# A change to a kernel

A Trainium2 kernel in raw Bass. Each change is traced through the code before it is run; then its result is given, and at the end why.

## The inputs

From the reference program:

~~~python
kernel_name = 'mk_xattn_ffn_d1_seqx_r4_d366f7'
~~~

The reference program's inputs, by name, type and shape:

~~~text
x: float32 [2, 1024, 256]
ctx_1024: float32 [2, 77, 256]
L0_xattn_ln_m_g: float32 [256]
L0_xattn_ln_m_b: float32 [256]
L0_xattn_ln_l_g: float32 [256]
L0_xattn_ln_l_b: float32 [256]
L0_xattn_Wq: float32 [256, 1024]
L0_xattn_Wkv: float32 [256, 2048]
L0_xattn_Wout: float32 [1024, 256]
L0_ffn_group_centroids: float32 [8, 256]
L0_ffn_expert_centroids: float32 [32, 256]
L0_ffn_bias: float32 [32]
L0_ffn_wg: float32 [32, 256, 512]
L0_ffn_wu: float32 [32, 256, 512]
L0_ffn_wd: float32 [32, 512, 256]
L0_ffn_sg: float32 [256, 512]
L0_ffn_su: float32 [256, 512]
L0_ffn_sd: float32 [512, 256]
~~~

## The kernel

This version passes the check below. Parts that the changes do not touch are left out, as marked.

~~~python
from contextlib import ExitStack
import concourse.bass as bass
from concourse import mybir
F32 = mybir.dt.float32
F32R = mybir.dt.float32r
I32 = mybir.dt.int32
U32 = mybir.dt.uint32
ALU = mybir.AluOpType
ACT = mybir.ActivationFunctionType
AX = mybir.AxisListType
P = 128
class Chain:
    def __init__(self, eng, sem):
        self.eng, self.sem, self.n = eng, sem, 0
    def done(self, ins):
        self.n += 1
        ins.then_inc(self.sem, 1)
    def wait(self):
        self.eng.wait_ge(self.sem, self.n)
QUADS = 4
KEY_TILES = 9
TURNS = 8
TURNS_B = TURNS // 2
GROUPS = 4
GT = 4
LAST_D = QUADS - 1
LAST_T = TURNS - 1
FILLS = 5
SCATTERS = GT * 4
WPIECES = 3
HIDS = 4
KEY_PIECES = 3
def turn_slots():
    slots = []
    for d in range(QUADS):
        n, ahead = (d + 1) % QUADS, -int(d == LAST_D)
        prev, behind = (d - 1) % QUADS, int(d == 0)
        pp = n // 2
        project = n % 2 == 0
        def nxt(*ev):
            return ev, ahead
        def own(*ev):
            return ev, 0
        def old(*ev):
            return ev, behind
        def values(make, block, kts):
            return [make("av", block, kt) for kt in kts]
        def project_q():
            return [nxt("q", pp, n % 2), nxt("hi", "q", pp, n % 2, (0, 1))]
        def project_k(i):
            return [nxt("k", pp, i), nxt("hi", "k", pp, i, (0, 1))]
        q_again, q_low = nxt("hi", "q", pp, n % 2, (2, 3)), nxt("lo", "q", pp, n % 2)
        k_low = [nxt("lo", "k", pp, i) for i in range(3)]
        first_values = values(own, d, (0, 1, 2))
        more_values = values(own, d, (3, 4, 5))
        last_values = values(old, prev, (6, 7, 8))
        own_max = [own("max", d, 1, i) for i in range(4)]
        next_max = [nxt("max", n, 0, i) for i in range(4)]
        out = [old("out", prev, i) for i in range(2)]
        after = {(0, 8): [own("row", d, 1), old("sum", prev)],
                 (1, 1): [],
                 (1, 2): [old("norm", prev), next_max[0]],
                 (1, 3): first_values + [next_max[1]]}
        if project:
            after[0, 0] = [own_max[0]] + project_k(0) + [own_max[1], k_low[0]]
            after[0, 2] = project_k(2) + [own_max[2], k_low[2]]
            after[0, 3] = project_k(1) + [k_low[1]]
            after[0, 5] = project_q() + [q_again] + last_values + [q_low, own_max[3]]
            after[1, 4] = [out[0], next_max[2]]
            after[1, 5] = [nxt("v", pp, 0), next_max[3]]
            after[1, 6] = more_values + [nxt("row", n, 0), out[1]]
            after[1, 7] = [nxt("v", pp, 1)]
            after[1, 8] = [nxt("v", pp, 2)]
        else:
            after[0, 0] = [own_max[0]] + project_q() + [own_max[1]]
            after[0, 3] = [own_max[2]]
            after[0, 5] = [q_again] + last_values + [q_low, own_max[3]]
            after[1, 4] = [out[0], next_max[2]]
            after[1, 6] = [out[1], next_max[3]] + more_values + [nxt("row", n, 0)]
        if d == 0:
            after[1, 1] = [own("w", 1)] + after[1, 1]
        if d == 2:
            after[1, 1] = [(("w", 0), -1)] + after[1, 1]
        for h in range(2):
            for kt in range(KEY_TILES):
                slots.append([own("st", d, h, kt)] + ([own("add", d, h, kt)] if kt else []) + after.get((h, kt), []))
    return slots
def extra_events():
    extra = {}
    def put(block, h, kt, place, *events):
        extra.setdefault((block // QUADS, block % QUADS, h, kt), []).extend((place, ev) for ev in events)
    def a(block, *events):
        put(block, 1, 3, "mid", *events)
    def b(block, *events):
        put(block, 1, 6, "row", *events)
    def c(block, *events):
        put(block, 0, 5, "end", *events)
    def d(block, *events):
        put(block, 1, 8, "end", *events)
    def ring(block, *events):
        put(block, 1, 0, "end", *events)
    def ring_early(block, *events):
        put(block, 0, 2, "end", *events)
    for j in range(FILLS):
        put(1 + j, 0, 6, "end", ("fill", j))
    a(0, ("cenn",))
    for i in range(4):
        a(6 + 2 * i, ("zs", i))
        ring(7 + 2 * i, ("zt", i))
        a(7 + 2 * i, ("ze", i))
        d(7 + 2 * i, ("zl", i))
    a(16, ("stat_a", 0))
    b(16, ("stat_b", 0))
    a(17, ("stat_a", 1))
    b(17, ("stat_b", 1))
    put(17, 1, 7, "end", ("root", 0), ("root", 1))
    a(18, ("norm_a", 0))
    b(18, ("norm_b", 0))
    d(18, ("norm_c", 0))
    ring(19, ("turned", 0, 0))
    a(19, ("low", 0, 0))
    b(19, ("norm_a", 1))
    d(19, ("norm_b", 1))
    ring_early(20, ("turned", 0, 1))
    c(20, ("low", 0, 1))
    ring(20, ("score", 0))
    a(20, ("scored", 0), ("top", 0))
    b(20, ("mask_a", 0))
    d(20, ("mask_b", 0))
    a(21, ("best_a", 0))
    b(21, ("best_b", 0))
    d(21, ("norm_c", 1))
    put(22, 0, 4, "end", ("gexp", 0))
    c(22, ("hot_a", 0))
    a(22, ("hot_b", 0))
    b(22, ("hot_c", 0))
    d(22, ("gates", 0))
    ring(23, ("pos", 0))
    a(23, ("places_a", 0))
    b(23, ("places_b", 0))
    ring_early(24, ("turned", 1, 0))
    c(24, ("low", 1, 0))
    ring(24, ("turned", 1, 1))
    a(24, ("low", 1, 1))
    ring(25, ("score", 1))
    a(25, ("scored", 1), ("top", 1))
    b(25, ("mask_a", 1))
    d(25, ("mask_b", 1))
    c(26, ("best_a", 1))
    a(26, ("best_b", 1), ("hot_a", 1))
    b(26, ("hot_b", 1))
    d(26, ("hot_c", 1))
    put(26, 1, 4, "end", ("gexp", 1))
    ring(27, ("pos", 1))
    a(27, ("places_a", 1))
    b(27, ("gates", 1))
    d(27, ("places_b", 1))
    spots = [(0, 2), (0, 7), (1, 2), (1, 7)]
    for i in range(SCATTERS):
        put(24 + i // 4, *spots[i % 4], "end", ("scat", 0, i))
        put(28 + i // 4, *spots[i % 4], "end", ("scat", 1, i))
    put(30, 0, 6, "end", ("wload", 0))
    put(30, 1, 3, "end", ("ws", 0))
    d(30, ("wl", 0))
    put(31, 0, 0, "end", ("wload", 1))
    put(31, 0, 5, "end", ("ws", 1))
    put(31, 1, 1, "end", ("wl", 1))
    put(31, 1, 5, "end", ("stat_a", 2))
    put(31, 1, 6, "end", ("stat_b", 2), ("wload", 2))
    put(31, 1, 8, "end", ("root", 2))
    return extra
def whole_plan():
    before = [("w", 0), ("kv", 0), ("zn",), ("k", 0, 0), ("hi", "k", 0, 0, (0, 1)), ("q", 0, 0), ("kv", 1),
              ("lo", "k", 0, 0), ("hi", "q", 0, 0, (0, 1)), ("hi", "q", 0, 0, (2, 3)), ("zc",), ("k", 0, 2),
              ("lo", "q", 0, 0), ("hi", "k", 0, 2, (0, 1)), ("k", 0, 1), ("lo", "k", 0, 2), ("bstat", 0),
              ("hi", "k", 0, 1, (0, 1)), ("bstat", 1), ("lo", "k", 0, 1), ("max", 0, 0, 0), ("v", 0, 0),
              ("max", 0, 0, 1), ("v", 0, 1), ("max", 0, 0, 2), ("v", 0, 2), ("max", 0, 0, 3), ("row", 0, 0)]
    plan = [(ev, 0) for ev in before]
    slots, extra = turn_slots(), extra_events()
    ahead = [ev for slot in slots for ev, back in slot if back == -1]
    assert set(ahead) <= set(before), set(ahead) - set(before)
    for T in range(TURNS):
        for slot in slots:
            more = extra.get((T,) + slot[0][0][1:], [])
            for n, (ev, back) in enumerate(slot):
                place = "row" if ev[0] == "row" else "mid" if n == len(slot) - 1 else None
                plan += [(new, T) for at, new in more if at == place]
                late = (ev, T - back) == (("out", LAST_D - 1, 1), LAST_T)
                if 0 <= T - back < TURNS and not late:
                    plan.append((ev, T - back))
                    if (ev, T - back) == (("out", LAST_D - 1, 0), LAST_T):
                        plan.append((("out", LAST_D - 1, 1), LAST_T))
                elif T == 0 and ev[0] == "out":
                    plan.append((("cen", ev[2]), 0))
            plan += [(new, T) for at, new in more if at == "end"]
    end = [ev for slot in slots for ev, back in slot if back == 1]
    assert [ev[0] for ev in end] == ["av"] * 3 + ["sum", "norm", "out", "out"]
    scats = [[("scat", g, i) for i in range(SCATTERS)] for g in range(GROUPS)]
    av, total, norm, outs = end[:3], end[3], end[4], end[5:]
    def hidden(c, ht):
        return [("up", c, ht), ("silu", c, ht)] + ([("high", c, ht - 1)] if ht else []) + \
               [("hid", c, ht)] + ([("lowh", c, ht - 1)] if ht else [])
    def last(c):
        return [("high", c, HIDS - 1), ("lowh", c, HIDS - 1), ("down", c), ("accout", c)]
    tail = av + [("up", 0, 0), ("norm_a", 2), ("norm_b", 2), total, ("silu", 0, 0), ("hid", 0, 0), ("up", 0, 1),
                 ("turned", 2, 0), ("turned", 2, 1), norm, ("silu", 0, 1), ("low", 2, 0), ("low", 2, 1), ("norm_c", 2),
                 ("hid", 0, 1), ("up", 0, 2), ("score", 2)] + outs
    tail += [("silu", 0, 2), ("high", 0, 0), ("lowh", 0, 0), ("scored", 2), ("hid", 0, 2), ("ws", 2), ("wl", 2),
             ("stat_a", 3), ("stat_b", 3), ("up", 0, 3), ("root", 3), ("high", 0, 1), ("lowh", 0, 1), ("top", 2),
             ("silu", 0, 3), ("high", 0, 2), ("lowh", 0, 2), ("hid", 0, 3), ("mask_a", 2), ("mask_b", 2),
             ("high", 0, 3), ("lowh", 0, 3), ("best_a", 2), ("best_b", 2), ("down", 0), ("accout", 0), ("up", 1, 0),
             ("norm_a", 3), ("norm_b", 3), ("silu", 1, 0), ("hid", 1, 0), ("turned", 3, 0), ("turned", 3, 1),
             ("hot_a", 2), ("up", 1, 1), ("hot_b", 2), ("hot_c", 2), ("low", 3, 0), ("low", 3, 1), ("gexp", 2),
             ("norm_c", 3), ("silu", 1, 1), ("high", 1, 0), ("hid", 1, 1), ("lowh", 1, 0), ("score", 3), ("pos", 2),
             ("up", 1, 2), ("gates", 2), ("places_a", 2), ("places_b", 2)] + scats[2]
    tail += [("silu", 1, 2), ("high", 1, 1), ("hid", 1, 2), ("lowh", 1, 1), ("up", 1, 3), ("scored", 3), ("top", 3),
             ("silu", 1, 3), ("high", 1, 2), ("hid", 1, 3), ("lowh", 1, 2), ("mask_a", 3), ("mask_b", 3),
             ("best_a", 3), ("best_b", 3)] + last(1) + [("hot_a", 3), ("hot_b", 3), ("hot_c", 3), ("gexp", 3)]
    tail += hidden(2, 0) + hidden(2, 1) + [("pos", 3), ("gates", 3), ("places_a", 3), ("places_b", 3)] + scats[3]
    tail += hidden(2, 2) + hidden(2, 3) + last(2)
    for ht in range(HIDS):
        tail += hidden(3, ht) + ([("ws1", ht)] if ht < WPIECES else [])
    tail += last(3)[:-1] + [("feed",), ("erow", 0), ("erow", 1)] + last(3)[-1:]
    return plan + [(ev, LAST_T) for ev in tail]
ROUTE_KINDS = ("turned", "score", "pos")
JOB_KINDS = ("k", "q", "v", "row", "sum", "out", "cen", "zt", "erow") + ROUTE_KINDS
def xattn_moe(nc, x, ctx_in, ln_m_g, ln_m_b, ln_l_g, ln_l_b, Wq, Wkv, Wout, group_c, expert_c, e_bias,
              wg, wu, wd, sg, su, sd, out):
    B, S, D = x.shape
    CT = ctx_in.shape[1]
    INNER = Wq.shape[1]
    DH = 64
    H = INNER // DH
    HP = H // 2
    DT = D // P
    QT_N = S // P
    NT = B * QT_N
    NTOK = B * S
    KEYS = S + CT
    KT_N = QT_N + 1
    G, E = group_c.shape[0], expert_c.shape[0]
    TOPG, TOPK = G // 2, 4
    PER_G = E // G
    HID = wg.shape[2]
    HT = HID // P
    CAP = max(1, int(NTOK / E * TOPK * 1.25))
    CAP_TILES = [(c, min(P, CAP - c)) for c in range(0, CAP, P)]
    CTL = len(CAP_TILES)
    SLOTS = E * CAP
    RW = D + 16
    TOK, GATES, IDS = D, D + 1, D + 1 + TOPK
    EPS = 1e-5
    GE = G + E
    FP = 64
    FJ = CAP // FP
    GTOK = GT * P
    PLAN = whole_plan()
    SCORES = [ev for ev, T in PLAN if ev[0] == "st" and T == 0]
    JOB, HI_N = {}, {}
    ROUTE_RING = 1 << 20
    jobs, route_jobs = 0, 0
    for ev, T in PLAN:
        if ev[0] in ROUTE_KINDS and ev[1] >= GROUPS // 2:
            JOB[ev, T] = ROUTE_RING + route_jobs
            route_jobs += 1
        elif ev[0] in JOB_KINDS:
            JOB[ev, T] = jobs
            jobs += 1
        if ev[0] == "down":
            for i in range(4):
                JOB["y", ev[1], i] = jobs
                jobs += 1
        if ev[0] == "hi" and ev[4][-1] == (1 if ev[1] == "k" else 3):
            HI_N[ev[1:4], T] = len(HI_N) + 1
    TURNED_IN = [T for ev, T in PLAN if ev[0] == "turned" and ev[2] == DT - 1]
    J_EXPERT = JOB[("erow", 0), LAST_T]
    assert J_EXPERT % 2 == 0 and jobs == J_EXPERT + DT
    assert DT == 2 and KT_N == KEY_TILES and TOPG == TOPK and B == 2 and TURNS == HP and HT == HIDS
    assert FJ == FILLS and FJ * FP == CAP and NT == GROUPS * GT
    NCHUNK = NTOK // 512
    O_T = QUADS
    MAX_T = O_T * 8
    PIECE = -(-(KEYS - 1) // KEY_PIECES) // 2 * 2
    PIECE_W = KEYS - (KEY_PIECES - 1) * PIECE
    assert PIECE_W >= PIECE and PIECE_W % 2 == 1 and PIECE_W < 512
    ST_T = O_T * 2 * KT_N
    ADD_T = O_T * 2 * (KT_N - 1)
    xslots = nc.dram_tensor("x_slots", [SLOTS + NTOK * TOPK, RW], F32, kind="Internal").ap()
    acc = nc.dram_tensor("acc_rows", [NTOK + CAP, D], F32, kind="Internal").ap()
    acc_halves = acc.rearrange("t (h d) -> (t h) d", h=2)
    assert CAP_TILES[-1][1] * 2 == P and D == 2 * P
    with ExitStack() as stack:
        def sb(name, shape, dt=F32):
            return stack.enter_context(nc.sbuf_tensor(name, shape, dt))
        def sem(name):
            return stack.enter_context(nc.semaphore(name))
        x_sb = sb("x_sb", [P, NT, D])
        spare = sb("spare", [P, 2 * 512])
        ctx_sb = spare[0:CT, 0:B * D].rearrange("p (t d) -> p t d", t=B)
        kvT = sb("kvT", [P, DT, B * KEYS])
        wout_sb = sb("wout_sb", [P, HP, D])
        ident4 = sb("ident4", [P, 4, P], F32R)
        mask4 = sb("mask4", [P, 4, P])
        W = DT * HID
        R_KV = 2 * DT * B * KEYS
        R_PAIR = 4 * (KEYS + 1)
        R_REST = 2 * R_PAIR + 4 * S + 2 * DT * 2 * P + 2 * P
        arena_r = sb("arena_r", [P, R_KV + R_REST], F32R)
        R_VALS = 2 * KT_N * 512
        arena = sb("arena", [P, R_VALS + 2 * KT_N * P + DT * 3 * P + 6 * 512])
        def carver(mem, start=0):
            at = [start]
            def carve(words, pattern=None, **dims):
                at[0] += words
                part = mem[:, at[0] - words:at[0]]
                return part.rearrange(pattern, **dims) if pattern else part
            return carve
        carve = carver(arena_r)
        kvT_hi, kvT_lo = (carve(DT * B * KEYS, "p (k n) -> p k n", k=DT) for _ in range(2))
        k1, k2 = [], []
        for _ in range(2):
            k1.append([carve(KEYS + 1) for _ in range(2)])
            k2.append([carve(KEYS + 1) for _ in range(2)])
        q1, q2 = ([carve(S) for _ in range(2)] for _ in range(2))
        w_hi, w_lo = (carve(DT * 2 * P, "p (k c n) -> p k c n", k=DT, c=2) for _ in range(2))
        neg = [carve(P) for _ in range(2)]
        carve = carver(arena)
        probsT = carve(2 * KT_N * 512, "p (a k n) -> p a k n", a=2, k=KT_N)
        vals = carve(2 * KT_N * P, "p (b k n) -> p b k n", b=2, k=KT_N)
        w_hp = carve(DT * 3 * P, "p (k c n) -> p k c n", k=DT, c=3)
        oT, rinv = (carve(512) for _ in range(2))
        R_SUM = R_VALS + 2 * KT_N * P + DT * 3 * P + 2 * 512
        rowsum = carve(4 * 512, "p (a h n) -> p a h n", a=2, h=2)
        z_sb = arena[:, 6144:6144 + QT_N * D].rearrange("p (t d) -> p t d", t=QT_N)
        zc_sb = arena[0:CT, 0:B * D].rearrange("p (t d) -> p t d", t=B)
        at_pair = [R_KV, R_KV + R_PAIR]
        over_kv = [i * B * KEYS for i in range(2 * DT)]
        at_hi = [[at_pair[0], at_pair[0] + W, at_pair[1]], [at_pair[1] + 2 * W, over_kv[0], over_kv[1]]]
        at_lo = [[at_pair[0] + 2 * W, at_pair[0] + 3 * W, at_pair[1] + W], [at_pair[1] + 3 * W, over_kv[2], over_kv[3]]]
        assert 4 * W <= R_PAIR and W <= S
        ws_hi, ws_lo = ([[arena_r[:, lo:lo + W] for lo in slot] for slot in at] for at in (at_hi, at_lo))
        carve = carver(arena_r, R_KV + 2 * R_PAIR)
        hid_hi, hid_lo = (carve(HT * 512, "p (k n) -> p k n", k=HT) for _ in range(2))
        xe_hi, xe_lo = (carve(DT * CAP, "p (k n) -> p k n", k=DT) for _ in range(2))
        assert 2 * HT * 512 == 4 * S and 2 * DT * CAP <= 2 * DT * 2 * P + 2 * P
        carve = carver(arena)
        w_raw = [carve(3 * W) for _ in range(2)]
        xg, y_sb = ([carve(CTL * n, "p (c n) -> p c n", c=CTL) for _ in range(2)] for n in (RW, D))
        silu = [carve(512) for _ in range(2)]
        assert 6 * W + 2 * CTL * (RW + D) + 2 * 512 <= R_VALS + KT_N * P
        shared_raw = [arena[:, R_VALS:R_VALS + W]]
        at_hid = [R_VALS + 2 * KT_N * P, R_VALS + KT_N * P, R_VALS + KT_N * P + 512, R_SUM]
        hid32 = [arena[:, lo:lo + 512] for lo in at_hid]
        hT_hi, hT_lo = kvT_hi[:, :, 0:NTOK], kvT_lo[:, :, 0:NTOK]
        def gate_up(pieces, i):
            return pieces[i].rearrange("p (k n) -> p k n", k=DT)
        def down_of(piece):
            return piece.rearrange("p (k n) -> p k n", k=HT)
        h_row = [kvT[:, g % 2, g // 2 * KEYS:g // 2 * KEYS + GT * RW].rearrange("p (t d) -> p t d", t=GT)
                 for g in range(GROUPS)]
        hT = [(kvT[:, 0, 0:DT * GTOK] if g == GROUPS - 1 else spare[:, 0:DT * GTOK])
              .rearrange("p (k n) -> p k n", k=DT) for g in range(GROUPS)]
        onehot, picked = ([hT[g][:, i, :].rearrange("p (t k e) -> p t k e", t=GT, k=TOPK) for g in range(GROUPS)]
                          for i in range(2))
        assert GT * RW <= KEYS and DT * GTOK <= KEYS and GTOK == GT * TOPK * E
        def h_tile(t):
            return h_row[t // GT][:, t % GT, 0:D]
        route = sb("route", [P, GT * (GE + 3 * E + G)])
        carve = carver(route)
        sc = carve(GT * GE, "p (t g) -> p t g", t=GT)
        masked, chosen, before = (carve(GT * E, "p (t e) -> p t e", t=GT) for _ in range(3))
        gmask = carve(GT * G, "p (t g) -> p t g", t=GT)
        fill = route[0:FP, 0:2 * RW].rearrange("p (j d) -> p j d", j=2)
        z_two = route[:, 0:2 * D].rearrange("p (t d) -> p t d", t=2)
        ident = sb("ident", [P, P])
        lower = sb("lower", [P, P])
        ones = sb("ones", [P, P])
        gb = sb("gb", [P, 4, DT])
        eps = sb("eps", [P, 1])
        bias_bc = sb("bias_bc", [P, E])
        cen = spare[0:GE, B * D:B * D + D]
        cstat = sb("cstat", [GE, 4])
        cT = sb("cT", [P, DT, GE])
        stats = sb("stats", [P, QT_N, 6])
        mv = sb("mv", [P, NT + B, 2])
        cstats = sb("cstats", [CT, B, 6])
        std = sb("std", [P, NT + B])
        rstd = sb("rstd", [P, NT + B])
        ssq = sb("ssq", [P, NT])
        rnorm = sb("rnorm", [P, NT])
        sq_junk = spare[0:GE, B * D + D:B * D + 2 * D]
        pos_of = sb("pos_of", [P, GT, TOPK])
        carries = sb("carries", [P, E])
        top8 = sb("top8", [P, NT, 8])
        top8i = sb("top8i", [P, NT, 8], U32)
        topf = sb("topf", [P, NT, TOPK])
        posk = sb("posk", [P, NT, TOPK])
        keep = sb("keep", [P, NT, TOPK])
        dropslot = sb("dropslot", [P, NT, TOPK])
        slot = sb("slot", [P, NT, TOPK], I32)
        ids = sb("ids", [P, 2, CTL], I32)
        slot_gate = sb("slot_gate", [P, 2, CTL])
# ... lines 403 to 407 left out
        ROWK = [slice(0, DH), slice(DH, P)]
        OTHER = [slice(DH, P), slice(0, DH)]
        MROW = [slice(DH, DH + 4), slice(0, 4)]
        K2ROWS = [DH + 4, P]
        ps_m = stack.enter_context(nc.psum_tensor("ps_m", [P, 3, 512], F32))
        ps_st = stack.enter_context(nc.psum_tensor("ps_st", [P, 2, 512], F32))
        ps_o = stack.enter_context(nc.psum_tensor("ps_o", [P, 512], F32))
        ps_t = [stack.enter_context(nc.psum_tensor(f"ps_t{i}", [P, 512], F32)) for i in range(2)]
# ... lines 416 to 443 left out
        st_ready, exp_done = sem("st_ready"), sem("exp_done")
# ... lines 445 to 451 left out
        def last_on_bank(jobs):
            return {jn % 2: jn for jn in sorted(jobs)}.values()
        def exp_of(T, d, h, kt):
            return T * ST_T + SCORES.index(("st", d, h, kt)) + 1 + 2
        def add_of(T, d, h, kt):
            return T * ADD_T + (d * 2 + h) * (KT_N - 1) + kt
        def bank_of(j):
            return route_bank[j % 2] if j >= ROUTE_RING else ps_t[j % 2][:, :]
        def free_of(j):
            return (route_free if j >= ROUTE_RING else job_free)[j % 2]
        def ready_of(j):
            return (route_ready if j >= ROUTE_RING else job_ready)[j % 2]
        def bank_free(eng, j, more=0):
            eng.wait_ge(free_of(j), j % ROUTE_RING // 2 + 1 + more)
        def job_done(eng, j, more=0):
            eng.wait_ge(free_of(j), j % ROUTE_RING // 2 + 2 + more)
        def job_filled(eng, j, more=0):
            eng.wait_ge(ready_of(j), j % ROUTE_RING // 2 + 1 + more)
        def pair_of(T, pp):
            return 2 * (T % TURNS_B) + pp
        block = stack.enter_context(nc.Block())
        @block.sync
        def _(sp):
            for i in range(2):
# ... lines 476 to 484 left out
            def load_pair(hp):
                for i, (w, col) in enumerate(((Wq, 0), (Wkv, 0), (Wkv, INNER))):
                    sp.dma_start(w_hp[:, :, i, :],
                                 w[:, hp * P + col:(hp + 1) * P + col].rearrange("(k p) n -> p k n", p=P))\
                      .then_inc(w_in, 16)
# ... lines 490 to 492 left out
            spare_rows = xslots[0:SLOTS, :].rearrange("(e j p) d -> j p e d", e=E, p=FP)
            def load_weights(slot, *parts):
                for i, w in enumerate(parts):
                    sp.dma_start(w_raw[slot][:, i * W:(i + 1) * W].rearrange("p (k n) -> p k n", n=w.shape[-1]),
                                 w).then_inc(ew_in[slot], 16)
            def load_down(slot, w):
                sp.dma_start(down_of(w_raw[slot][:, 2 * W:3 * W]), w).then_inc(down_in[slot], 16)
            def of_expert(w, e):
                return w[bass.ds(e, 1)].rearrange("o (k p) n -> p (o k) n", p=P)
            def rows_of(par, e):
                sp.dma_start(xg[par][:, 0:CTL - 1, :],
                             xslots[bass.ds(e * CAP, (CTL - 1) * P), :].rearrange("(c p) d -> p c d", p=P))\
                  .then_inc(rows_in[par], 16)
                lo, rows = CAP_TILES[-1]
                sp.dma_start(xg[par][0:rows, CTL - 1, :], xslots[bass.ds(e * CAP + lo, rows), :])\
                  .then_inc(rows_in[par], 16)
                sp.dma_start(xg[par][rows:P, CTL - 1, D:RW], xslots[bass.ds(e * CAP + lo, rows), D:RW])\
                  .then_inc(rows_in[par], 16)
            for n, (ev, T) in enumerate(PLAN):
                if ev[0] == "k" and ev[2] == 1 and (T or ev[1]):
                    pp = ev[1]
                    sp.wait_ge(pair_hi, max(HI_N[("k", pp, i), T] for i in range(3)))
                    for h in range(2):
                        sp.dma_start(k2[pp][h][ROWK[h], 0:KEYS].bitcast(F32), k1[pp][h][ROWK[h], 0:KEYS].bitcast(F32))\
                            .then_inc(copies_in[pp], 16)
                if ev[0] == "v" and ev[2] == 2 and 2 * T + ev[1] + 1 < 2 * TURNS:
                    job_filled(sp, JOB[ev, T])
                    nxt = 2 * T + ev[1] + 1
                    load_pair(pair_of(nxt // 2, nxt % 2))
                if ev[0] == "fill":
                    j = ev[1]
# ... lines 524 to 527 left out
                if ev == ("wload", 0):
                    sp.wait_ge(o_ready, LAST_T * O_T + 2)
                    sp.dma_start(gate_up(shared_raw, 0), sg.rearrange("(k p) n -> p k n", p=P)).then_inc(ew_in[0], 16)
                if ev == ("wload", 1):
                    sp.wait_ge(w_lo_done, 1)
                    sp.dma_start(gate_up(shared_raw, 0), su.rearrange("(k p) n -> p k n", p=P)).then_inc(ew_in[0], 16)
                if ev == ("wload", 2):
                    sp.wait_ge(o_ready, TURNS * O_T)
                    sp.wait_ge(added, add_of(LAST_T, LAST_D, 0, 5))
                    load_down(0, sd.rearrange("(k p) n -> p k n", p=P))
                if ev[0] == "sum" and n > PLAN.index((("wload", 2), LAST_T)):
                    job_filled(sp, JOB[ev, T])
                    sp.wait_ge(added, add_of(LAST_T, LAST_D, 1, KT_N - 1))
                    load_weights(1, *(of_expert(w, 0) for w in (wg, wu)))
                    load_down(1, of_expert(wd, 0))
# ... lines 543 to 551 left out
            def feed(par, turn, weights):
                e = turn * 2 + par
                if weights:
                    sp.wait_ge(w_lo_done, turn * (2 * WPIECES) + par * WPIECES)
                    load_weights((par + 1) % 2, *(of_expert(w, e) for w in (wg, wu)))
                sp.wait_ge(job_ready[1], (J_EXPERT // 2 - 2 + 1) + e)
                sp.wait_ge(ids_done, e * 3 + 3)
                rows_of(par, e)
                if weights:
                    if not isinstance(turn, int):
                        sp.wait_ge(ey_ready, (e - 1) * CTL)
                    load_down((par + 1) % 2, of_expert(wd, e))
# ... lines 564 to 570 left out
            sp.wait_ge(final_out, 16 * B)
        @block.gpsimd
        def _(pool):
            seq = Chain(pool, pool_seq)
# ... lines 575 to 611 left out
            for ev, T in PLAN:
# ... lines 613 to 633 left out
                if kind == "norm":
                    job_done(pool, JOB[("sum", ev[1]), T])
                    pool.wait_ge(o_free, T * O_T + ev[1] + 2)
                    pool.tensor_tensor(oT[:, :], oT[:, :], rinv[:, :], ALU.mult).then_inc(o_normed, 1)
# ... lines 638 to 646 left out
                if kind == "scat":
# ... lines 648 to 653 left out
                    pool.indirect_dma_start(
                        out=xslots[:, :],
                        out_offset=bass.IndirectOffsetOnAxis(ap=slot[:, g * GT + t, k:k + 1].bitcast(U32), axis=0),
                        in_=h_row[g][:, t, :], in_offset=None).then_inc(xslots_out, 16)
            pool.wait_ge(acc_in, 16 * NCHUNK)
            def add(par, turn):
                e = turn * 2 + par
                pool.wait_ge(ysb_ready, e * CTL + CTL + 2)
                pool.sem_inc(pool_step, 1)
                for c in range(CTL):
                    dst, w = (acc_halves, P) if c == CTL - 1 else (acc, D)
                    pool.indirect_dma_start(
                        out=dst[:, :], in_=y_sb[par][:, c, 0:w], in_offset=None, compute_op=ALU.add,
                        out_offset=bass.IndirectOffsetOnAxis(ap=ids[:, par, c:c + 1].bitcast(U32), axis=0))\
                        .then_inc(add_out, 16)
                pool.wait_ge(add_out, (e + 1) * 16 * CTL)
                pool.sem_inc(ysb_free, 1)
            with pool.Fori(0, E // 2) as i:
                add(0, i)
                add(1, i)
        @block.tensor
        def _(pe):
            pe.wait_ge(consts, 1)
# ... lines 677 to 683 left out
            def product(ps, pairs):
                for n, (a, m) in enumerate(pairs):
                    mm = pe.matmul(ps, a, m, start=(n == 0), stop=(n == len(pairs) - 1))
                return mm
            def split_pairs(a_hi, a_lo, m_hi, m_lo):
                return [(a_hi, m_hi), (a_hi, m_lo), (a_lo, m_hi)]
            pe.wait_ge(pair_consts, 1)
            def up(slot, width, ht, x_hi, x_lo, g0):
                pe.wait_ge(gu_free, g0 + ht + 1)
                c = slice(ht * P, (ht + 1) * P)
                for i, bank in enumerate((ps_m, ps_st)):
                    w_h, w_l = gate_up(ws_hi[slot], i), gate_up(ws_lo[slot], i)
                    mm = product(bank[:, ht % 2, 0:width],
                                 [p for k in range(DT)
                                  for p in split_pairs(w_h[:, k, c], w_l[:, k, c], x_hi(k), x_lo(k))])
                mm.then_inc(gu_ready, 1)
            def down(slot, tiles, banks, g0, claim, done):
                d_h, d_l, d_raw = down_of(ws_hi[slot][2]), down_of(ws_lo[slot][2]), down_of(w_raw[slot][:, 2 * W:3 * W])
                order = [(k, c) for k in range(HT) for c in range(2)]
                order += [(k, c) for c in range(2, len(tiles)) for k in range(HT)]
# ... lines 704 to 720 left out
            for ev, T in PLAN:
                kind, a = ev[0], ev[1] if len(ev) > 1 else None
                batch = T // TURNS_B
                if (ev, T) in JOB:
# ... lines 725 to 727 left out
                    if jn == ROUTE_RING + 1:
                        pe.wait_ge(o_free, TURNS * O_T + 1)
                if kind == "zc":
                    pe.wait_ge(z_ready, 3)
# ... lines 732 to 743 left out
                if kind in ("k", "q"):
# ... lines 745 to 748 left out
                    if T % TURNS_B == 0 and pp == 0 and kind == "k":
                        if i == 2 and batch == 0:
                            pe.wait_ge(ctx_ready, DT)
                        elif batch == 0:
                            pe.wait_ge(kv_split[0], DT * (i + 1))
                        elif i == 0:
                            pe.wait_ge(kv_split[1], 4)
                    lo += batch * KEYS
                    c = int(kind == "k")
                    if w == CT:
                        pairs = [(w_hp[:, k, c, :], kvT[:, k, lo:lo + w]) for k in range(DT)]
# ... lines 760 to 772 left out
                if kind == "max":
# ... lines 774 to 786 left out
                    mm.then_inc(max_ready, 1)
                if kind == "row":
                    _, d, h = ev
                    pe.wait_ge(max_done, T * MAX_T + d * 8 + h * 4 + 4 + 1)
                    pe.matmul(bank[:, :], neg[h], ident4[:, :, :].rearrange("p a n -> p (a n)"),
                              start=True, stop=True).then_inc(ready_of(jn), 1)
                if kind == "st":
# ... lines 794 to 809 left out
                    if kt == 0:
                        job_done(pe, JOB[("row", d, h), T])
                    pe.matmul(ps_st[0:rows, n % 2, :], k2[pp][h][kr, r], q2[h][kr, c:c + 512],
                              start=False, stop=True).then_inc(st_ready, 1)
                if kind == "av":
# ... lines 815 to 824 left out
                    if kt == KT_N - 1:
                        mm.then_inc(o_ready, 1)
                if kind == "sum":
                    pe.wait_ge(added, add_of(T, a, 1, KT_N - 1))
                    for h in range(2):
# ... lines 830 to 882 left out
            def turn_rows(par, turn):
                pe.wait_ge(rows_in[par], turn * 48 + 48)
                for k in range(DT):
                    jj = J_EXPERT + par * DT + k
                    bank_free(pe, jj, turn * DT)
                    for c, (lo, rows) in enumerate(CAP_TILES):
                        mm = pe.transpose(ps_t[jj % 2][:, lo:lo + rows], xg[par][0:rows, c, k * P:(k + 1) * P],
                                          ident[0:rows, 0:rows])
                    mm.then_inc(job_ready[jj % 2], 1)
            def expert_up(par, turn):
                e = turn * 2 + par
                pe.wait_ge(w_lo_done, e * WPIECES + 2 * WPIECES - 1)
                for k in range(DT):
                    job_done(pe, J_EXPERT + par * DT + k, turn * DT)
                for ht in range(HT):
                    up((par + 1) % 2, CAP, ht, lambda k: xe_hi[:, k, :], lambda k: xe_lo[:, k, :],
                       NCHUNK * HT + turn * (2 * HT) + par * HT)
            def expert_down(par, turn):
                pe.wait_ge(w_lo_done, turn * (2 * WPIECES) + (par + 2) * WPIECES)
                y0 = turn * (2 * CTL) + par * CTL
                down((par + 1) % 2, CAP_TILES,
                     [ey_bank[(par * CTL + c) % 2][:, 0:P if c == CTL - 1 else D] for c in range(CTL)],
                     NCHUNK * HT + turn * (2 * HT) + par * HT,
                     lambda c: pe.wait_ge(ysb_ready, y0 + c + 1), [ey_ready] * CTL)
# ... lines 907 to 918 left out
            expert_down(1, last)
        @block.vector
        def _(dve):
            seq = Chain(dve, dve_seq)
# ... lines 923 to 929 left out
            def spread(src, sts, lo, n, rows=P):
                for t in range(n):
                    seq.done(dve.bn_stats(sts[0:rows, t, :], src[0:rows, t, :]))
                seq.wait()
                for t in range(n):
                    seq.done(dve.bn_aggr(mv[0:rows, lo + t, :], sts[0:rows, t, :]))
                seq.wait()
                dve.sem_inc(var_ready, 1)
            def scaled(dst, src, lo, n, rows=P):
                for t in range(n):
                    seq.done(dve.tensor_scalar(dst[0:rows, t, :], src[0:rows, t, :], mv[0:rows, lo + t, 0:1],
                                               rstd[0:rows, lo + t:lo + t + 1], ALU.subtract, ALU.mult))
                seq.wait()
            def second_variance(t, roots_in):
                dve.wait_ge(std_ready, roots_in)
                seq.done(dve.reciprocal(rstd[:, t], std[:, t]))
                seq.wait()
                for _ in range(2):
                    seq.done(dve.tensor_tensor(mv[:, t, 1], mv[:, t, 1], rstd[:, t], ALU.mult))
                    seq.wait()
                dve.sem_inc(var_ready, 1)
            def both_norms(t, roots_in):
                dve.wait_ge(std_ready, roots_in)
                seq.done(dve.reciprocal(std[:, t], std[:, t]))
                seq.wait()
                seq.done(dve.tensor_tensor(rstd[:, t], rstd[:, t], std[:, t], ALU.mult))
                seq.wait()
# ... lines 957 to 969 left out
            def low_hid(n):
                dve.wait_ge(hid_hi_done, n + 1)
                ht = n % HT
                dve.tensor_tensor(hid_lo[:, ht, :], hid32[ht][:, :], hid_hi[:, ht, :].bitcast(F32), ALU.subtract)\
                   .then_inc(hid_done, 1)
            def top4(g, src, width):
                for i in range(GT):
                    seq.done(dve.max(top8[:, g * GT + i, :], src[:, i, 0:width]))
                seq.wait()
                for i in range(GT):
                    t = g * GT + i
                    seq.done(dve.max_index(top8i[:, t, :], top8[:, t, :], src[:, i, 0:width]))
                seq.wait()
                seq.done(dve.tensor_copy(topf[:, group(g), :], top8i[:, group(g), 0:TOPK]))
                seq.wait()
            def group(g):
                return slice(g * GT, (g + 1) * GT)
            def hot(g, dst, width):
                seq.done(dve.tensor_tensor(dst, topf[:, group(g), :].unsqueeze(3).broadcast_to([P, GT, TOPK, width]),
                                           iota_e[:, 0:width].unsqueeze(1).unsqueeze(1)
                                           .broadcast_to([P, GT, TOPK, width]), ALU.is_equal))
                seq.wait()
            def mask_groups_a(g):
                gh = picked[g][:, :, :, 0:G]
                hot(g, gh, G)
                seq.done(dve.tensor_reduce(gmask, gh.rearrange("p t k g -> p t g k"), AX.X, ALU.add))
                seq.done(dve.tensor_tensor(sc[:, :, G:GE], sc[:, :, G:GE],
                                           bias_bc[:, :].unsqueeze(1).broadcast_to([P, GT, E]), ALU.add))
                seq.wait()
            def mask_groups_b(g):
                m4 = masked.rearrange("p t (g i) -> p t g i", i=PER_G)
                seq.done(dve.tensor_tensor(m4, sc[:, :, G:GE].rearrange("p t (g i) -> p t g i", i=PER_G),
                                           gmask.unsqueeze(3).broadcast_to([P, GT, G, PER_G]), ALU.mult))
                seq.wait()
                seq.done(dve.tensor_scalar(gmask, gmask, -1.0, 1e9, ALU.add, ALU.mult))
                seq.wait()
                seq.done(dve.tensor_tensor(m4, m4, gmask.unsqueeze(3).broadcast_to([P, GT, G, PER_G]), ALU.add))
                seq.wait()
            def best_experts(g):
                seq.done(dve.tensor_tensor(keep[:, group(g), :], top8[:, group(g), 0:TOPK],
                                           top8[:, group(g), 0:1].broadcast_to([P, GT, TOPK]), ALU.subtract))
                seq.wait()
                dve.sem_inc(gate_in, 1)
            def count_experts(g):
                if g:
                    seq.done(dve.tensor_copy(before[:, 0, :], carries[:, :]))
                else:
                    seq.done(dve.memset(before[:, 0, :], 0.0))
                seq.wait()
                for i in range(1, GT):
                    seq.done(dve.tensor_tensor(before[:, i, :], before[:, i - 1, :], chosen[:, i - 1, :], ALU.add))
                    seq.wait()
                dve.sem_inc(chosen_ready, 1)
                if g < GROUPS - 1:
                    seq.done(dve.tensor_tensor(carries[:, :], before[:, GT - 1, :], chosen[:, GT - 1, :], ALU.add))
# ... lines 1025 to 1038 left out
            def places_a(g, jn):
                h = group(g)
                job_filled(dve, jn)
                pos = bank_of(jn)[:, 0:GT * E].rearrange("p (t e) -> p t e", t=GT)
                dve.tensor_tensor(picked[g], onehot[g], pos.unsqueeze(2).broadcast_to([P, GT, TOPK, E]), ALU.mult)\
                   .then_inc(free_of(jn), 1)
                job_done(dve, jn)
                seq.done(dve.tensor_reduce(pos_of[:, :, :], picked[g], AX.X, ALU.add))
                seq.wait()
            def places_b(g):
# ... lines 1049 to 1057 left out
                seq.wait()
                seq.done(dve.tensor_tensor(slot[:, h, :], posk[:, h, :], dropslot[:, h, :], ALU.add))
                seq.wait()
                dve.sem_inc(slots_ready, 1)
# ... lines 1062 to 1076 left out
            for ev, T in PLAN:
# ... lines 1078 to 1152 left out
                if kind == "max":
# ... lines 1154 to 1156 left out
                    dve.tensor_reduce(neg[h][:, c:c + 1], ps_m[:, :, 0:PIECE_W], AX.XY, ALU.max, negate=True)\
                       .then_inc(max_done, 1)
                if kind == "row":
                    _, d, h = ev
                    r = MROW[h]
                    c = d % 2 * 512
                    job_filled(dve, jn)
                    dve.tensor_tensor(q2[h][r, c:c + 512], bank[r, :],
                                      mask4[r, :, :].rearrange("p a n -> p (a n)"), ALU.mult).then_inc(free, 1)
                if kind == "sum":
                    job_filled(dve, jn)
                    dve.reciprocal(rinv[:, :], bank[:, :]).then_inc(free, 1)
# ... lines 1169 to 1268 left out
                if kind == "ws1":
                    weights_lo_1 = slice(a * W, (a + 1) * W)
                    dve.wait_ge(w_hi_done, WPIECES + a + 1)
                    dve.tensor_tensor(ws_lo[1][a], w_raw[1][:, weights_lo_1], ws_hi[1][a].bitcast(F32),
                                      ALU.subtract).then_inc(w_lo_done, 1)
            def weights_lo(slot, idx, piece):
                dve.wait_ge(w_hi_done, idx + 1)
                dve.tensor_tensor(ws_lo[slot][piece], w_raw[slot][:, piece * W:(piece + 1) * W],
                                  ws_hi[slot][piece].bitcast(F32), ALU.subtract).then_inc(w_lo_done, 1)
            def hidden(g0, width, between=None):
                split = width // P * P
                def low(ht):
                    dve.wait_ge(hid_hi_done, g0 + ht + 1)
                    dve.tensor_tensor(hid_lo[:, ht, 0:split], hid32[ht][:, 0:split],
                                      hid_hi[:, ht, 0:split].bitcast(F32), ALU.subtract).then_inc(hid_done, 1)
# ... lines 1284 to 1293 left out
            def rows_lo(par, turn):
                for k in range(DT):
                    jn = J_EXPERT + par * DT + k
                    dve.wait_ge(xe_hi_done, turn * (2 * DT) + par * DT + k + 1)
                    dve.tensor_tensor(xe_lo[:, k, :], bank_of(jn)[:, 0:CAP], xe_hi[:, k, :].bitcast(F32),
                                      ALU.subtract).then_inc(free_of(jn), 1)
            def slot_gates(par, turn):
                e = turn * 2 + par
                dve.wait_ge(rows_in[par], turn * 48 + 48)
                dve.wait_ge(ysb_free, e + 1)
                dve.tensor_copy(ids[:, par, 0:CTL - 1], xg[par][:, 0:CTL - 1, TOK]).then_inc(ids_done, 1)
                dve.tensor_scalar(ids[:, par, CTL - 1:CTL], xg[par][:, CTL - 1, TOK:TOK + 1], 2.0, half_row[:, 0:1],
                                  ALU.mult, ALU.add).then_inc(ids_done, 1)
                dve.scalar_tensor_tensor(picks[:, :, :], xg[par][:, :, IDS:IDS + TOPK], iota_e[:, bass.ds(e, 1)],
                                         xg[par][:, :, GATES:GATES + TOPK], ALU.is_equal, ALU.mult)\
                   .then_inc(picked_up, 1)
                dve.wait_ge(picked_up, e + 1)
                dve.tensor_reduce(slot_gate[:, par, :], picks[:, :, :], AX.X, ALU.add).then_inc(ids_done, 1)
            def expert(par, turn, more=True):
                n = turn * (2 * WPIECES) + (par + 2) * WPIECES
                hidden(NCHUNK * HT + turn * (2 * HT) + par * HT, CAP,
                       (lambda ht: ht < 2 and weights_lo(par, n + ht, ht)) if more else None)
                slot_gates(par, turn)
                if more:
                    rows_lo((par + 1) % 2, turn + par)
                    for piece in range(2, WPIECES):
                        weights_lo(par, n + piece, piece)
# ... lines 1321 to 1324 left out
            expert(1, E // 2 - 1, False)
        @block.scalar
        def _(act):
            act.preload_act_table(ACT.Sqrt)
# ... lines 1329 to 1331 left out
            def root(n, lo, cnt, rows=P):
                act.wait_ge(var_ready, n)
                act.activation(std[0:rows, lo:lo + cnt], mv[0:rows, lo:lo + cnt, 1], ACT.Sqrt, bias=eps[0:rows, :])\
                   .then_inc(std_ready, 1)
# ... lines 1336 to 1345 left out
            def high_hid(n):
                act.wait_ge(gu_free, n + 2 + 1)
                act.activation(hid_hi[:, n % HT, :], hid32[n % HT][:, :], ACT.Copy).then_inc(hid_hi_done, 1)
            act.wait_ge(pair_consts, 1)
            for ev, T in PLAN:
# ... lines 1351 to 1441 left out
                if kind == "ws1":
# ... lines 1443 to 1446 left out
                    act.activation(ws_hi[1][a], w_raw[1][:, a * W:(a + 1) * W], ACT.Copy).then_inc(w_hi_done, 1)
            def weights_hi(slot, piece):
                act.activation(ws_hi[slot][piece], w_raw[slot][:, piece * W:(piece + 1) * W], ACT.Copy)\
                   .then_inc(w_hi_done, 1)
            def activate(g0, width, between=None):
                split = width // P * P
                def high(ht):
                    act.wait_ge(gu_free, g0 + ht + 2 + 1)
                    act.activation(hid_hi[:, ht, 0:split], hid32[ht][:, 0:split], ACT.Copy)\
                       .then_inc(hid_hi_done, 1)
# ... lines 1457 to 1465 left out
            def rows_hi(par, turn):
                for k in range(DT):
                    jn = J_EXPERT + par * DT + k
                    job_filled(act, jn, turn * DT)
                    act.activation(xe_hi[:, k, :], bank_of(jn)[:, 0:CAP], ACT.Copy).then_inc(xe_hi_done, 1)
            def expert(par, turn, more=True):
                def first_pieces(ht):
                    if ht == 0:
                        act.wait_ge(ew_in[par], turn * 32 + 64)
                    if ht < 2:
                        weights_hi(par, ht)
                def y_out(c):
                    w = P if c == CTL - 1 else D
                    act.wait_ge(ey_ready, turn * (2 * CTL) + par * CTL + c + 1)
                    act.activation(y_sb[par][:, c, 0:w], ey_bank[(par * CTL + c) % 2][:, 0:w], ACT.Copy,
                                   scale=slot_gate[:, par, c:c + 1])\
                       .then_inc(ysb_ready, 1)
# ... lines 1483 to 1496 left out
_INS = ['x', 'ctx_1024', 'L0_xattn_ln_m_g', 'L0_xattn_ln_m_b', 'L0_xattn_ln_l_g', 'L0_xattn_ln_l_b', 'L0_xattn_Wq',
        'L0_xattn_Wkv', 'L0_xattn_Wout', 'L0_ffn_group_centroids', 'L0_ffn_expert_centroids', 'L0_ffn_bias',
        'L0_ffn_wg', 'L0_ffn_wu', 'L0_ffn_wd', 'L0_ffn_sg', 'L0_ffn_su', 'L0_ffn_sd']
def kernel(**inputs):
# ... lines 1501 to 1506 left out
    for name in _INS:
        a = _np.ascontiguousarray(inputs[name])
        arrays[f"in_{name}_dram"] = a
        args.append(nc.dram_tensor(f"in_{name}_dram", a.shape, _mybir.dt.from_np(a.dtype), kind="ExternalInput").ap())
    out = nc.dram_tensor("out_0_dram", inputs['x'].shape, F32, kind="ExternalOutput").ap()
# ... lines 1512 to 1515 left out
~~~

## The check

Each version is built for the chip and then run in the instruction-level simulator with its race detector on. The run must end, and the outputs must be finite and agree with the reference within bounds. A version can fail by a data race, a semaphore race, a deadlock, NaN or inf, wrong values, a read of memory that it has not written, or a refusal by the build. The simulator fills memory that was never written with NaN and refuses most reads of bytes that still belong to an earlier tile.

## Change 1, to the kernel above

~~~diff
--- before.py
+++ after.py
@@ -56,27 +56,37 @@
         last_values = values(old, prev, (6, 7, 8))
         own_max = [own("max", d, 1, i) for i in range(4)]
         next_max = [nxt("max", n, 0, i) for i in range(4)]
-        out = [old("out", prev, i) for i in range(2)]
-        after = {(0, 8): [own("row", d, 1), old("sum", prev)],
+        out_a = old("out", prev, 0)
+        out_b = ("out", (d - 2) % QUADS, 1), int(d < 2)
+        after = {(0, 1): [own_max[1]],
+                 (0, 8): [own("row", d, 1)],
+                 (1, 0): [old("sum", prev)],
                  (1, 1): [],
                  (1, 2): [old("norm", prev), next_max[0]],
-                 (1, 3): first_values + [next_max[1]]}
+                 (1, 3): first_values + [next_max[1]],
+                 (1, 4): [out_a, next_max[2]]}
         if project:
-            after[0, 0] = [own_max[0]] + project_k(0) + [own_max[1], k_low[0]]
-            after[0, 2] = project_k(2) + [own_max[2], k_low[2]]
-            after[0, 3] = project_k(1) + [k_low[1]]
-            after[0, 5] = project_q() + [q_again] + last_values + [q_low, own_max[3]]
-            after[1, 4] = [out[0], next_max[2]]
+            after[0, 0] = [own_max[0]] + project_k(0)
+            after[0, 1] += [k_low[0]]
+            after[0, 2] = project_k(2) + [out_b]
+            after[0, 3] = [own_max[2], k_low[2]]
+            after[0, 4] = project_k(1)
+            after[0, 5] = [own_max[3], k_low[1]]
+            after[0, 6] = project_q() + [q_again]
+            after[0, 7] = last_values + [q_low]
             after[1, 5] = [nxt("v", pp, 0), next_max[3]]
-            after[1, 6] = more_values + [nxt("row", n, 0), out[1]]
+            after[1, 6] = more_values + [nxt("row", n, 0)]
             after[1, 7] = [nxt("v", pp, 1)]
             after[1, 8] = [nxt("v", pp, 2)]
         else:
-            after[0, 0] = [own_max[0]] + project_q() + [own_max[1]]
+            after[0, 0] = [own_max[0]] + project_q()
+            after[0, 2] = [out_b]
             after[0, 3] = [own_max[2]]
-            after[0, 5] = [q_again] + last_values + [q_low, own_max[3]]
-            after[1, 4] = [out[0], next_max[2]]
-            after[1, 6] = [out[1], next_max[3]] + more_values + [nxt("row", n, 0)]
+            after[0, 4] = [q_again] + last_values[:2] + [q_low]
+            after[0, 5] = [own_max[3]]
+            after[0, 7] = last_values[2:]
+            after[1, 6] = [next_max[3]]
+            after[1, 7] = more_values + [nxt("row", n, 0)]
         if d == 0:
             after[1, 1] = [own("w", 1)] + after[1, 1]
         if d == 2:
@@ -92,7 +102,7 @@
     def a(block, *events):
         put(block, 1, 3, "mid", *events)
     def b(block, *events):
-        put(block, 1, 6, "row", *events)
+        put(block, 1, 7 - block % 2, "row", *events)
     def c(block, *events):
         put(block, 0, 5, "end", *events)
     def d(block, *events):
@@ -185,15 +195,14 @@
             for n, (ev, back) in enumerate(slot):
                 place = "row" if ev[0] == "row" else "mid" if n == len(slot) - 1 else None
                 plan += [(new, T) for at, new in more if at == place]
-                late = (ev, T - back) == (("out", LAST_D - 1, 1), LAST_T)
-                if 0 <= T - back < TURNS and not late:
+                if 0 <= T - back < TURNS:
                     plan.append((ev, T - back))
                     if (ev, T - back) == (("out", LAST_D - 1, 0), LAST_T):
                         plan.append((("out", LAST_D - 1, 1), LAST_T))
-                elif T == 0 and ev[0] == "out":
+                elif T == 0 and ev[0] == "out" and ev[1] == LAST_D:
                     plan.append((("cen", ev[2]), 0))
             plan += [(new, T) for at, new in more if at == "end"]
-    end = [ev for slot in slots for ev, back in slot if back == 1]
+    end = [ev for slot in slots for ev, back in slot if back == 1 and ev != ("out", LAST_D - 1, 1)]
     assert [ev[0] for ev in end] == ["av"] * 3 + ["sum", "norm", "out", "out"]
     scats = [[("scat", g, i) for i in range(SCATTERS)] for g in range(GROUPS)]
     av, total, norm, outs = end[:3], end[3], end[4], end[5:]
~~~

### Trace

1. The diff hunk by hunk.
- `turn_slots`: the second half of each `out` moves one block later, as `out_b = ("out", (d - 2) % QUADS, 1), int(d < 2)` at (0,2). `sum` moves from (0,8) to (1,0). Max 1 moves to (0,1). Projections, low parts and `last_values` are spread over (0,0) to (0,7). In even blocks the values and the next row move to (1,7). This renumbers `JOB`, and so the two banks of `ps_t`, with `job_free` and `job_ready`.
- `b()`: the slot becomes `7 - block % 2`.
- `whole_plan`: `late` is dropped, `cen` is limited to `ev[1] == LAST_D`, and `end` excludes `("out", LAST_D - 1, 1)`.

2. Do the builder's own assertions hold? The events with back 1 come, in slot order, from d=0: out(2,1), three av, sum, norm, out(3,0); and from d=1: out(3,1). With out(2,1) excluded, the list is three av, sum, norm, out, out, as the assert demands. The ahead events of d=3 are the same names as before. For the last turn, out(2,1) would need T=8 through `out_b`; it is appended only behind out(2,0) at block 31 (1,4), so it occurs once. At T=0, out(3,0) gives cen 0 in block 0 and out(3,1) gives cen 1 in block 1 (0,2); out(2,1) gives nothing. Job counts are unchanged, so `J_EXPERT % 2 == 0` keeps its value.

3. Does `b()` still find a row? Even blocks are the non-project ones, whose row now lies at (1,7), and 7-0=7. Odd blocks keep (1,6), and 7-1=6. Every `b` event is therefore still emitted. The "mid" events at (1,3) still precede `next_max[1]`.

4. Does the later out_b overtake its consumers? Block 16's `stat_a` for group 0 is at (1,3). The column half is `d % 2 * 512`, so d=2 feeds group 0, and out(2,1) of T=3 comes at block 16 (0,2). Group 1 is fed by d=3: out(3,1) of T=3 comes at block 17 (0,2), and `stat_a` 1 at block 17 (1,3). On `oT`, out_b at (0,2) precedes that block's av 8 at (0,7) and the norm at (1,2). The plan order holds there.

5. Does `wload` 0 hang? It stands at block 30 (0,6) and waits `o_ready, LAST_T * O_T + 2`, met by av(1,8) of T=7, which is now at (0,7). That lies later in the plan, but only SP is held, and no SP event falls in between. PE reaches that av, so SP is released.

6. Ring order in a project block: k0 (0,0), k2 and out_b (0,2), k1 (0,4), q (0,6), row (0,8), sum (1,0). Each job waits for the bank used two jobs before. out_b needs k0, whose low is at (0,1). k1 needs k2, low at (0,3). q needs out_b, consumed at its own event. row needs k1, low at (0,5). sum needs q, low at (0,7). Every release precedes its claim in the plan.

7. Ring order in a plain non-project block: q (0,0), out_b (0,2), row (0,8). row needs q's bank; `q_low` is at (0,4). This also holds.

8. Non-project blocks with an extra job remain. `ring_early(20, ("turned", 0, 1))` puts a job at the end of block 20 (0,2). Block 20 is T=5, d=0, n=1, so it is non-project. Group 0 is below `GROUPS // 2`, so the job stays on the `ps_t` ring. Call q(0,1) at (0,0) job j. The next job is out(2,1) of T=4 at (0,2), j+1. Then turned(0,1), at the end of that slot, is j+2. No other event of (0,0) to (0,2) is in `JOB_KINDS`: st, add and max are not.

Previously out_b was absent from (0,2), so turned was j+1 on the other bank, and j+2 was the row at (0,8), behind `q_low` at (0,5).

9. What does turned now wait for? `bank_free` asks `j % ROUTE_RING // 2 + 1`, and `job_done(j)` asks for one more. For j+2, bank_free is j//2+2, exactly "job j released". Job j is q, whose bank is read by `q_again` and `q_low`, both at (0,4) in `[q_again] + last_values[:2] + [q_low]`. The preamble agrees with release at the low part: k(0,0) is job 0, q job 1, and k(0,2) comes only after `("lo", "k", 0, 0)`, then k(0,1) only after `("lo", "q", 0, 0)`. The claim lines for PE (725-727) and the q low handler are left out, but a bank used by j+2 without that wait would be overwritten before its readers.

10. Can the readers reach (0,4) while PE stands at turned? Each engine walks `PLAN` in order, in its own stream. The vector engine must first pass `own_max[2]` at (0,3): its `tensor_reduce` reads `ps_m`, filled by PE's max, which ends in `mm.then_inc(max_ready, 1)`. PE issues that max after turned, and the Trainium skill's big-picture page gives each engine its own program counter and instruction stream, so PE's stream stands at the turned wait. The scalar engine must likewise pass the score of slot (0,3) before `q_again`, and PE also issues that score after turned.

The cycle is: PE at turned(0,1) waits for q's bank; that bank waits for `q_low`; the vector engine before `q_low` waits for max(0,1,2); that matmul lies behind turned on PE. Nothing outside the cycle adds to `job_free` on that parity.

11. Is it schedule dependent? No. The wait count is fixed by the numbering and both streams are fixed by the plan. Block 24 has the same shape with turned(1,0), but block 20 comes first. The `ring` jobs at (1,0) follow `sum` and `q_low`, so those are not affected: score at block 20 would need row's bank, released at (0,8).

12. Weighing. Assertions, statistics order, `b()`, `wload` and ordinary blocks all close. The one fault is certain on any schedule: out_b inserted at (0,2) shifts turned onto q's bank while q's low part stays at (0,4). The remaining doubt is the unprinted claim and release lines; if the claim were absent, the failure would be a race instead. The forecast is a deadlock at block 20.

Verdict before the run: it deadlocks (chance of passing: 5 in 100).

### Result

The version failed with a data race.

~~~text
RaceCondition: Single-core race (core 0)
WRITE(arena) without proper synchronization with prior op READ(arena) which is PE instruction #202, but this WRITE is only synchronized with PE instructions through #193.
Prior Instruction I-2525 :  PE Matmult wait:S[exp_done]>=18 out=[dt.float32@ps_o_set:[[512, 64], [1, 512]]] in=[dt.float32@arena_set+3072:[[15360, 128], [1, 512]], dt.float32@arena_set+9984:[[15360, 128], [1, 64]]] start_tensor_calc=False stop_tensor_calc=False tile_size=(128, 64) tile_position=(0, 0) 
Current Instruction I-10861 : ACT Activation wait:S[st_ready]>=25 out=[dt.float32@arena_set+3072:[[15360, 128], [1, 512]]] in=[dt.float32@ps_st_set:[[1024, 128], [1, 512]], 0, 1, 0] func=ActivationFunctionType.Exp  update:S[exp_done]++1
~~~

## Trying a fix

The ACT Exp waits `st_ready>=25`, so it serves score index 24, block 1 `("st", 1, 0, 6)`. It writes arena+3072, `probsT[:, 0, 6]`. PE #202 reads those words with `exp_done>=18` and arena+9984, `vals` tile 6: `av(0, 6)`. The score covers PE only through #193. In project blocks `after[0, 7] = last_values + [q_low]` puts av 6 and 7 behind the scores whose exponentials overwrite their tiles. A repair must issue av 6 by (0,5) and av 7 by (0,6); av 8 may stay at (0,7). (0,5) serves both, like the other branch's early pair. Steps 8 to 10 also hold for `turned` in blocks 20 and 24, likely through the left-out claim: (0,4) follows `q_low` and precedes `low`.

~~~diff
--- before.py
+++ after.py
@@ -72,7 +72,7 @@
             after[0, 3] = [own_max[2], k_low[2]]
             after[0, 4] = project_k(1)
-            after[0, 5] = [own_max[3], k_low[1]]
+            after[0, 5] = [own_max[3], k_low[1]] + last_values[:2]
             after[0, 6] = project_q() + [q_again]
-            after[0, 7] = last_values + [q_low]
+            after[0, 7] = last_values[2:] + [q_low]
             after[1, 5] = [nxt("v", pp, 0), next_max[3]]
             after[1, 6] = more_values + [nxt("row", n, 0)]
@@ -111,5 +111,5 @@
         put(block, 1, 0, "end", *events)
     def ring_early(block, *events):
-        put(block, 0, 2, "end", *events)
+        put(block, 0, 4, "end", *events)
     for j in range(FILLS):
         put(1 + j, 0, 6, "end", ("fill", j))
~~~

The scores of tiles 6, 7 and 8 now follow the av reads of those tiles, so `st_ready` orders each overwrite. `turned` now claims q's bank after `q_low` in the plan, and its `low` at (0,5) frees the bank before `sum`. Job order and counts stay the same. The remaining risk is a left-out handler whose wait assumed the old places of `out` or `cen`; no printed line shows one, so a pass is likelier than not. Chance of passing: 82 in 100.

The patched version passed the check.

The pass confirms that the patch cures the race: the av reads now precede the scores that reuse their tiles. It gives up part of the spread: av 6 and 7 return to (0,5), though av 7 could stand at (0,6). The "must" in the try holds only for a repair by plan order; making each Exp also wait for the old reads of its tile would order them too (not run). The `ring_early` hunk rests on a left-out claim, and no run tested it alone, so the cycle is not proven. The patched version was not run on a chip.

## Why change 1 failed

An old `av` tile must precede the score that reuses its `probsT` tile, because on PE Exp waits only for that score. Only the plan order keeps this rule. Before the change, `last_values` stood at (0,5): scores 6 to 8 then followed the reads on PE, and the Trainium skill's TensorE page says matmuls start and complete in program order.

A chip could be harmed: its engines run independently, so Exp may replace probabilities before or during the read (not run).

The trace in hindsight. No step visited the `probsT` tiles. Step 1 noted that `last_values` is spread, but step 4 checked only "On `oT`, out_b at (0,2) precedes that block's av 8 at (0,7)", and step 6 checked only the ring. The consumers of a late `av` were checked, not the score whose Exp reuses its input. Setting `last_values = values(old, prev, (6, 7, 8))` beside slots (0,6) and (0,7), with the size of `probsT`, would have shown it.

Step 12's "The one fault is certain on any schedule" is false as to number, and its forecast of block 20 is false as to order: this race arises in turn 0, block 1, long before block 20. Its claim that "ordinary blocks all close" is false too, since every project block has the race.

The cycle of steps 8 to 10 is likely real, but no run reached it without the race or without the moved `ring_early`. In the patched version `turned` stands at the end of (0,4), behind `q_low` and `own_max[2]`, so PE has already issued the max that the vector engine needs to reach `q_low`.

To carry over. When a schedule change moves a late read of a buffer that the next block reuses, compare each read's slot with the slot that issues the overwriting tile, not only with the read's consumers and its bank ring.
